# A change to a kernel

A Trainium2 kernel in raw Bass for eight cores. Each change is traced through the code before it is run; then its result is given, and at the end why.

## The inputs

From the reference program:

~~~python
kernel_name = 'mk_decoder_postln_d1_seqx_r4_c0ace6'
~~~

The reference program's inputs, by name, type and shape, before any split over the cores:

~~~text
x: float32 [4, 512, 256]
ctx_512: float32 [4, 1024, 128]
L0_attn_Wq: float32 [256, 1024]
L0_attn_Wk: float32 [256, 1024]
L0_attn_Wv: float32 [256, 1024]
L0_attn_Wo: float32 [1024, 256]
L0_attn_bo: float32 [256]
L0_xattn_Wk: float32 [256, 256]
L0_xattn_bk: float32 [256]
L0_xattn_Wq: float32 [256, 256]
L0_xattn_bq: float32 [256]
L0_xattn_Wv: float32 [256, 256]
L0_xattn_bv: float32 [256]
L0_xattn_Wck: float32 [128, 256]
L0_xattn_bck: float32 [256]
L0_xattn_Wcq: float32 [256, 256]
L0_xattn_bcq: float32 [256]
L0_xattn_Wcv: float32 [128, 256]
L0_xattn_bcv: float32 [256]
L0_xattn_Wp: float32 [256, 256]
L0_xattn_bp: float32 [256]
L0_ffn_w1: float32 [1024, 256]
L0_ffn_conv_w: float32 [1024, 1, 3]
L0_ffn_conv_b: float32 [1024]
L0_ffn_w2: float32 [256, 1024]
~~~

## The kernel

This version passes the check below. Parts that the changes do not touch are left out, as marked.

~~~python
from contextlib import ExitStack
import concourse.bass as bass
import numpy as np
from concourse import mybir
ALU = mybir.AluOpType
ACT = mybir.ActivationFunctionType
AX = mybir.AxisListType
F32 = mybir.dt.float32
F32R = mybir.dt.float32r
BF16 = mybir.dt.bfloat16
F16 = mybir.dt.float16
CORES = 8
P = 128
B, S, D = 4, 512, 256
CTX, CD = 1024, 128
H = 16
TT = S // P
KT = D // P
# ... lines 19 to 43 left out
BOTH = 2
# ... lines 45 to 50 left out
QUAD = 4
# ... lines 52 to 58 left out
def owners(units, who):
    count, out = {}, []
    for n in range(units):
        w = who(n)
        count[w] = count.get(w, 0) + 1
        out.append((w, count[w]))
    return out
def wide_blocks(u):
    return [(j, qt, c + (qt - j) * P) for j, c in WIDE_UNITS[u] for qt in range(j, TT)]
# ... lines 68 to 77 left out
def second_steps():
    steps = []
    for q in range(QUADS):
# ... lines 81 to 86 left out
        for near, p, u in order:
            steps.append(Step(len(steps), near, p, u))
# ... lines 89 to 91 left out
for _q in range(QUADS):
    _pairs = (2 * _q, 2 * _q + 1)
    GROUPS2 += [(False, (p,)) for p in _pairs] if _q in SINGLE_QUADS else [(False, _pairs)]
    GROUPS2.append((True, _pairs))
FIRST = [min(s.t for s in STEPS if s.near == near and s.pair in pairs) for near, pairs in GROUPS2]
GROUP_OF = {(near, p): g for g, (near, pairs) in enumerate(GROUPS2) for p in pairs}
LAST_OF, LAST_IN_SET, FIRST_IN_SET = {}, {}, {}
for _s in STEPS:
    LAST_OF[_s.near, _s.pair] = _s.t
    LAST_IN_SET[_s.set] = _s.t
    FIRST_IN_SET.setdefault(_s.set, _s.t)
TICKS = len(STEPS) + LAG
SLOT_ORDER = [(near, p) for near, pairs in GROUPS2 for p in pairs]
CLEARED = {one: n + 1 for n, one in enumerate(one for one in SLOT_ORDER if one[1] >= RING2)}
# ... lines 106 to 112 stand in the diff
    near, pairs = GROUPS2[g]
    if near:
        return ([("near_b", g, p, ab) for p in pairs for ab in range(BOTH)] + [("near_a", g, ab) for ab in range(BOTH)]
                + [("halo", g, 0)])
    return ([("cross", g, p, ab, tile, half) for p in pairs for tile in range(2) for half in range(2) for ab in range(BOTH)]
            + [("halo", g, half) for half in range(2)])
HALO_ITEM = 2 * QUAD
def turn_items(g):
    pairs = GROUPS2[g][1]
    first, many = BOTH * (pairs[0] % 2), BOTH * len(pairs)
    tiles = [[QUAD * tile + n for n in range(first, first + many)] for tile in range(2)]
    return ([tiles[0] + tiles[1]] if len(pairs) == 1 else tiles) + [[HALO_ITEM]]
def side_schedule():
    at = {}
    def put(t, unit):
        at.setdefault(t, []).append(unit)
    units = []
    for g in range(len(GROUPS2)):
        turn = FIRST[g] - TURN_AHEAD
        turns = [("turn", g, part) for part in range(len(turn_items(g)))]
# ... lines 133 to 136 left out
        for n, unit in enumerate(turns):
            put(turn + n, unit)
        units += [(unit, turn - TURN_LAG) for unit in group_units(g)]
# ... lines 140 to 148 left out
    for n, unit in enumerate(LATE_UNITS):
        put(quiet + n, unit)
    for quad in range(QUADS):
        for near in (False, True):
            c, half = divmod(quad, 2)
            t = LAST_IN_SET[2 * quad + int(near)] + LAG + 3
            if c > 0:
                t = max(t, FINISH_EARLY[near] + 3)
            put(t, ("join", near, c, half))
            if half == 1:
                FINISH.setdefault(FINISH_EARLY[near] if c == 0 else TICKS + int(near), []).append((near, c))
    order = [unit for t in sorted(at) for unit in at[t]]
    return order, at
# ... lines 162 to 168 stand in the diff
KEPT_AT = {unit: n + 1 for n, unit in enumerate(BY_ACT_SIDE)}
SIDE_TICKS = max(max(SIDE_AT), TICKS + 1) + 1
SIDE_OWN = owners(len(SIDE), lambda n: "act" if SIDE[n] in KEPT_AT else "dve")
def last_turn(g):
    return ("turn", g, len(turn_items(g)) - 1)
def last_halo(g):
# ... lines 175 to 187 stand in the diff
    out, turn = [], 0
# ... lines 189 to 194 stand in the diff
    return out
BANK2 = banks2()
BEFORE2 = [max((m for m in range(n) if BANK2[m] == BANK2[n]), default=None) for n in range(len(UNITS2))]
WIDE_TURNS = {(6, 1): 0, (7, 1): 1, (10, 1): 2, (11, 1): 3, (14, 1): 4, (15, 1): 5}
STAGED = [unit for unit in UNITS2 if unit[0] in ("q", "k", "cq", "ck")]
COLS = {"q": 0, "k": 1, "cq": 2, "ck": 3}
def decoder_layer(nc, a, out):
    ctx = ExitStack()
    with ctx:
        def sb(name, shape, dt, scope=ctx):
            return scope.enter_context(nc.sbuf_tensor(name, shape, dt))
        def sem(name):
            return ctx.enter_context(nc.semaphore(name))
# ... lines 208 to 213 left out
        own_mask = sb("own_mask", [P, TT, MASKED], F32R)
        halo_mask = sb("halo_mask", [P, TT, P], F32R)
        own = sb("own", [P, TT, NQ], F32)
        join = sb("join", [P, 2, P], F32)
        halo_valid = sb("halo_valid", [P, 1], F32)
        eps = sb("eps", [P, 1], F32)
# ... lines 220 to 234 left out
        xs = sb("xs", [P, TT, D], F32)
        x1 = xs
        xt = sb("xt", [P, KT, S], F32)
# ... lines 238 to 242 left out
        ct = sb("ct", [P, CTX], F32, wroom)
# ... lines 244 to 248 left out
        x2 = sb("x2", [P, 3, D], F32)
        x1_own = x2
        stats = sb("stats", [P, TT, 6], F32)
        mv = sb("mv", [P, TT, 2], F32)
        sd = sb("sd", [P, TT], F32)
        rstd = sb("rstd", [P, TT], F32)
# ... lines 255 to 261 left out
        mx = sb("mx", [P, GRP, TT], F32)
        halo_q = sb("halo_q", [P, 2 * RING2, P], F32R)
        nmx = sb("nmx", [P, GRP, 2, TT], F32R)
        nm = sb("nm", [2 * TT, GRP, P], F32R)
        rec = sb("rec", [P, 2, TT], F32)
# ... lines 267 to 279 left out
        y1t = sb("y1t", [P, 8, S], F32, arena)
# ... lines 281 to 283 left out
        wx = {n: sb(n, [P, KT, D], F32, arena) for n in ("wxq", "wxk", "wxv", "wxcq", "wxp")}
        wx["wxck"] = sb("wxck", [P, D], F32, arena)
        wx["wxcv"] = sb("wxcv", [P, D], F32, arena)
# ... lines 287 to 312 left out
        v64 = sb("v64", [P, H, TT, 193], BF16, vroom)
        vroom.close()
        vroom = ExitStack()
        v16 = sb("v16", [P, H, TT, V2], F32, vroom)
        vc16 = sb("vc16", [P, H, CTX // P, V2], F32, vroom)
        vroom.close()
        v_held = sb("v_held", [P, H * TT * 193], BF16)
# ... lines 320 to 323 left out
        own_mask_in = sb("own_mask_in", [P, TT, MASKED], F32, sroom)
        halo_mask_in = sb("halo_mask_in", [P, TT, P], F32, sroom)
# ... lines 326 to 348 left out
        y1 = sb("y1", [P, TT, H * DH1], F32, yroom)
# ... lines 350 to 354 left out
        yt = sb("yt", [P, KT, NQ], F32, yroom)
        yt_halo = sb("yt_halo", [P, KT, P], F32, yroom)
        yroom.close()
        y_held = sb("y_held", [P, TT * H * DH1], F32)
        del y_held
        ps = ctx.enter_context(nc.psum_tensor("ps", [P, 4, BANK], F32))
        ps_s = ctx.enter_context(nc.psum_tensor("ps_s", [P, 2, BANK], F32))
        ps_o = ctx.enter_context(nc.psum_tensor("ps_o", [P, 2, BANK], F32))
        staged = {("ck", 0): st_ck0, ("ck", 1): st_ck1, ("k", 0): st_k0, ("k", 1): st_k1,
                  ("q", 0): st_q0, ("q", 1): st_q1, ("cq", 0): st_cq0, ("cq", 1): st_cq1}
# ... lines 365 to 370 stand in the diff
        p1, p1_act, p1_dve = sem("p1"), sem("p1_act"), sem("p1_dve")
        v_a, v_b, v_c = sem("v_high"), sem("v_mid"), sem("v_low")
        qk_hi, slots_ready, x_bo = sem("qk_high"), sem("slots_ready"), sem("x_plus_bo")
        loaded = [sem(f"wide_loaded{s}") for s in range(GRP)]
        second_loaded = [sem(f"wide_second_loaded{s}") for s in range(GRP)]
        max_rows = [sem(f"wide_max_rows{s}") for s in range(GRP)]
        row_ready, row_read = sem("wide_row_ready"), sem("wide_row_read")
        maxed, max_turned, max_kept = sem("wide_maxed"), sem("wide_max_turned"), sem("wide_max_kept")
        scored, exped = sem("wide_scored"), sem("wide_exped")
        split_v, split_p = sem("wide_split_by_vector"), sem("wide_split_by_pool")
        summed, stored = sem("wide_summed"), sem("wide_stored")
        own2 = [("act", BY_ACT2.index(unit) + 1) if unit in BY_ACT2 else ("dve", BY_DVE2.index(unit) + 1)
                for unit in UNITS2]
        y_turned, y1t_kept, halo_spread = sem("y1_turned_early"), sem("y1t_kept_early"), sem("halo_spread")
        p2, p2_act, p2_dve = sem("p2"), sem("p2_act"), sem("p2_dve")
        st_hi, st_lo = sem("stage_high"), sem("stage_low")
        ln_var, ln_sd = sem("ln_var"), sem("ln_sd")
        x1_done = sem("x1_done")
        slots_set, v_ones = sem("slots_set"), sem("v_ones")
        head_loaded = [[sem(f"{kind}_loaded{s}") for s in range(RING2)] for kind in ("cross", "near")]
        side_ready, side_read = sem("side_ready"), sem("side_read")
        own_maxed, side_kept = sem("own_maxed"), sem("side_kept")
        halo_set, rows_cleared = sem("halo_set"), sem("rows_cleared")
        own_scored, own_exped = sem("own_scored"), sem("own_exped")
        own_summed, sums_kept, y_done = sem("own_summed"), sem("sums_kept"), sem("y_done")
        N3 = 16
        own3 = owners(N3, lambda n: "act" if n in (2, 3, 4, 14) else "dve")
        p3, p3_act, p3_dve = sem("p3"), sem("p3_act"), sem("p3_dve")
        d1_done, xq_done, diag_done = sem("d1_done"), sem("xq_done"), sem("diag_done")
        mid, conved, silued, absed, largest_in = (sem(n) for n in ("mid_tap", "conved", "silued", "absed", "largest_in"))
        h_scaled, hq_done, out_done = sem("h_scaled"), sem("hq_done"), sem("out_done")
# ... lines 402 to 412 left out
        def unit_bank(n):
            b = BANK2[n]
            return ps[:, b, :] if b < 4 else first_side_bank(b - 4)
        def first_side_bank(b):
            return ps_s[:, b, :] if b < 2 else ps_o[:, 3 - b, :]
        def v_dst(m):
            t = vc16 if m < 4 else v16
            at = 2 * (m if m < 4 else m - 4)
            return t[:, :, at:at + 2, 0:DH2].rearrange("p h t d -> p t h d")
# ... lines 422 to 425 left out
        def stage_of(m):
            which, c, half = STAGED[m]
            first, width = (0, NQ) if which in ("q", "cq") else (half * S, S)
# ... lines 429 to 437 left out
        def staged_bank(m):
            return unit_bank(AT2[STAGED[m]])
# ... lines 440 to 442 left out
        def _(eng):
# ... lines 444 to 453 left out
            for n, name in enumerate(("L0_attn_bo", "L0_xattn_bp")):
                setup.append((rows[:, n, :], a[name].partition_broadcast(P)))
            for n, name in enumerate(("L0_xattn_bq", "L0_xattn_bk", "L0_xattn_bcq", "L0_xattn_bck", "L0_xattn_bv",
                                      "L0_xattn_bcv")):
                setup.append((cols[:, n, :], a[name].rearrange("(c p) -> p c", p=P)))
# ... lines 459 to 469 left out
            def max_row(s):
                to = qk2[WIDE_MAX_ROW:WIDE_MAX_ROW + 2, s, 1, :]
                eng.dma_start(to.bitcast(F32).rearrange("r (a n) -> r a n", a=TT), nm[:, s, :].bitcast(F32))\
# ... lines 473 to 482 left out
            for g in range(GROUPS):
                for i in range(GRP):
                    if g + 1 < GROUPS:
                        eng.wait_ge(scored, (g * GRP + i + 1) * WIDE_U)
                        eng.wait_ge(p1_dve, 8 + 2 * (2 * (g + 1) + i % 2 + 1))
                        load_qk(i, g + 1)
                    if g * GRP + i + 2 < H:
                        eng.wait_ge(max_kept, g * GRP + i + 3)
                        max_row((i + 2) % GRP)
                    if g + 1 < GROUPS:
                        load_second(i, g + 1)
                    if (g, i) == (GROUPS - 1, 0):
                        eng.dma_start(cs[:], a["ctx_512"].rearrange("a (t p) d -> p (a t) d", p=P)).then_inc(c_in, 16)
                    if (g, i) == (GROUPS - 1, 1):
# ... lines 497 to 503 stand in the diff
            def staged_until(which, c):
                eng.wait_ge(st_lo, max(m for m, unit in enumerate(STAGED) if unit[0:2] == (which, c)) + 1)
            def load_keys(near, p):
                c, first = divmod(BOTH * p * DH2, P)
                src, to = staged["k" if near else "ck", c][first:first + BOTH * DH2], keys_of(near, p)
                for rows, part in ((slice(0, MIXED), src), (slice(MIXED, STACK), src[:, 0, :])):
                    eng.dma_start(to[rows, :].bitcast(F32), part.bitcast(F32)).then_inc(head_loaded[near][p % RING2], 16)
            def load_q(near, p):
                for ab in range(BOTH):
                    c, first = divmod((BOTH * p + ab) * DH2, P)
                    src, to = staged["q" if near else "cq", c][first:first + DH2], qpad_of(near, p, ab)
# ... lines 515 to 520 left out
            staged_until("ck", 0)
            for p in range(RING2):
                load_keys(False, p)
            staged_until("cq", 0)
# ... lines 525 to 545 left out
        def _(eng):
# ... lines 547 to 550 left out
            def turn(bank, src, n=4):
# ... lines 552 to 568 left out
            def turn_max(n):
# ... lines 570 to 574 left out
                elif n - 4 < 2 * (8 - EARLY):
                    eng.wait_ge(p1_dve, 8 + 2 * EARLY + n - 3)
                elif sum(1 for head, _ in WIDE_TURNS if head + 1 < n):
                    eng.wait_ge(y1t_kept, sum(1 for head, _ in WIDE_TURNS if head + 1 < n))
                eng.transpose(ps[0:2 * TT, 3, 0:P], nmx[:, n % GRP, :, :].bitcast(F32).rearrange("p r t -> p (r t)"),
# ... lines 580 to 624 left out
            for n in range(10):
                free(own1, n, p1_act, p1_dve)
                bank = bank1(n)
                if n < 2:
                    eng.wait_ge(x_in, 16)
                    mm = turn(bank, lambda t: xs[:, t, n * P:(n + 1) * P])
                else:
# ... lines 632 to 635 left out
                    for kt in range(KT):
                        mm = eng.matmul(bank, xt[:, kt, t * P:(t + 1) * P], wv[:, kt, half * 512:half * 512 + 512],
# ... lines 638 to 655 left out
            def project(n, bank):
                c, which = divmod(n - 10, 2)
                w = wk if which else wq
                for kt in range(KT):
                    mm = eng.matmul(bank, w[:, kt, c * P:(c + 1) * P], xt[:, kt, :],
# ... lines 661 to 678 left out
            def between(n, u):
# ... lines 680 to 682 left out
                elif u == 1 and 2 <= n < 2 + 2 * (8 - EARLY):
                    eng.wait_ge(max_kept, n + 2)
                    project(N1 + n - 2, ps[:, 3, :])
                elif (n, u) in WIDE_TURNS:
# ... lines 687 to 689 left out
                    turn(ps[:, 3, :], lambda t: y1[:, t, c * P:(c + 1) * P]).then_inc(y_turned, 1)
# ... lines 691 to 706 left out
            def unit2(n):
                kind, *what = UNITS2[n]
                if BEFORE2[n] is not None:
                    who, count = own2[BEFORE2[n]]
                    eng.wait_ge(p2_act if who == "act" else p2_dve, count)
                product2(kind, what, unit_bank(n)).then_inc(p2, 1)
            def product2(kind, what, bank):
                if kind == "ct":
                    if what[0] == 0:
                        eng.wait_ge(row_read, H * WIDE_R)
                        eng.wait_ge(max_kept, H)
                        eng.wait_ge(y1t_kept, len(WIDE_TURNS))
                        eng.wait_ge(c_in, 16)
                    mm = turn(bank, lambda t: cs[:, 4 * what[0] + t, :])
                elif kind == "y":
                    eng.wait_ge(stored, H)
                    mm = turn(bank, lambda t: y1[:, t, what[0] * P:(what[0] + 1) * P])
                elif kind == "out":
                    if what[0] == 0:
                        emptied(("y", 7))
                        eng.wait_ge(wo_in, 16)
                    for t in range(2):
                        at = 2 * what[0] + t
                        for c in range(8):
                            mm = eng.matmul(bank[:, t * D:(t + 1) * D], y1t[:, c, at * P:(at + 1) * P], wo[:, c, :],
                                            start=(c == 0), stop=(c == 7))
# ... lines 733 to 739 stand in the diff
                elif kind == "cv":
                    for t in range(2):
                        at = 2 * what[0] + t
                        mm = eng.matmul(bank[:, t * D:(t + 1) * D], ct[:, at * P:(at + 1) * P], wx["wxcv"][:, :],
                                        start=True, stop=True)
                elif kind == "xo":
                    if what[0] == 0:
                        eng.wait_ge(x1_done, 1)
                    for t in range(TT):
                        mm = eng.matmul(bank[:, 0:NQ], x1[:, t, what[0] * P:(what[0] + 1) * P], own[:, t, :],
                                        start=(t == 0), stop=(t == TT - 1))
# ... lines 751 to 756 stand in the diff
                        mm = eng.matmul(bank[:, 0:src.shape[1]], wx["wx" + kind][:, kt, what[0] * P:(what[0] + 1) * P], src,
                                        start=(kt == 0), stop=(kt == KT - 1))
                elif kind == "v":
                    for t in range(2):
                        at = 2 * (what[0] - 4) + t
                        for kt in range(KT):
                            mm = eng.matmul(bank[:, t * D:(t + 1) * D], xt[:, kt, at * P:(at + 1) * P],
                                            wx["wxv"][:, kt, :], start=(kt == 0), stop=(kt == KT - 1))
                elif what[0] == 0:
                    for x, (c0, c1) in enumerate(TILE_COLS):
# ... lines 767 to 773 left out
            def emptied(unit):
                who, count = own2[AT2[unit]]
                eng.wait_ge(p2_act if who == "act" else p2_dve, count)
            for n in range(AT2["v", 4]):
                unit2(n)
            def keys(j, n=P):
                return slice(j * P, j * P + n)
            def side(n):
                kind, *what = SIDE[n]
# ... lines 783 to 786 left out
                if SIDE[n] in LATE_UNITS:
                    product2(kind, what, bank).then_inc(side_ready, 1)
                    return
                if kind in ("turn", "join"):
                    if kind == "turn":
                        g, part = what
# ... lines 793 to 800 left out
                    else:
                        near, c, half = what
# ... lines 803 to 807 left out
                g = what[0]
# ... lines 809 to 818 left out
                if kind == "cross":
                    p, ab, tile, half = what[1:]
                    c0, c1 = TILE_COLS[tile]
                    head_in(p)
                    mm = eng.matmul(bank, qpad_of(near, p, ab)[:, c0:c1], keys_of(near, p)[:, keys(half * TT, S)],
                                    start=True, stop=True)
                elif kind == "near_b":
                    p, ab = what[1:]
# ... lines 827 to 831 left out
                elif kind == "near_a":
                    ab = what[1]
# ... lines 834 to 840 left out
                else:
                    half = what[1]
                    eng.wait_ge(halo_set, SLOT_ORDER.index((near, pairs[-1])) + 1)
                    for p in pairs:
                        mm = eng.matmul(bank, halo_q[:, RING2 * int(near) + p % RING2, :],
                                        keys_of(near, p)[:, keys(half * TT, S)], start=(p == pairs[0]),
# ... lines 847 to 882 left out
                    first = s.u == 0 and x == 0
                    last = s.u == (NEAR_UNITS if s.near else CROSS_UNITS) - 1 and x == len(s.pieces) - 1
                    mm = eng.matmul(ps_o[V2 * strip:V2 * strip + V2, 0, q0:q0 + w], v,
                                    probs[:, s.t % PRING, ab, c:c + w], start=first, stop=last, skip_group_check=True)
                mm.then_inc(own_summed, 1)
            def keep_awake(n, bank):
                for _ in range(n):
                    eng.matmul(bank, identb[:, :], w1t[:, 0, 0:BANK], start=True, stop=True)
            eng.wait_ge(slots_set, 2)
            eng.wait_ge(v_ones, 1)
# ... lines 893 to 912 stand in the diff
                    own_weigh(k - 1)
            for tick in range(TICKS, SIDE_TICKS):
                sides(tick)
            def project(n, c):
                for x in range(2 if n == 0 else 1):
                    lhs = yt_halo[:, c, :] if n else yt[:, c, TILE_COLS[x][0]:TILE_COLS[x][1]]
                    mm = eng.matmul(out_bank(n, x), lhs, wx["wxp"][:, c, :], start=(c == 0), stop=(c == KT - 1))
                return mm
            eng.wait_ge(own_exped, len(STEPS))
            eng.wait_ge(y_done, 2)
            for n in range(2):
                project(n, 0)
            keep_awake(9, ps_o[:, 0, :])
            for n in range(N3):
                keep_awake(AWAKE.get(n, 0), ps_o[:, 0, :])
# ... lines 928 to 933 left out
                elif n in (2, 14):
                    eng.wait_ge(diag_done, 1 if n == 2 else 2)
                    tiles = 3 if n == 2 else 2
                    mm = eng.matmul(bank[:, 0:tiles * P], ones[:, :], diag[:, 0:tiles, :], start=True, stop=True)
                elif n < 5:
# ... lines 939 to 942 left out
                elif n < 13:
# ... lines 944 to 948 left out
                elif n == 13:
                    eng.wait_ge(largest_in, HC)
                    mm = turn(bank, lambda t: hmax[:, t * P:(t + 1) * P], 2)
                else:
                    for part in range(2):
                        eng.wait_ge(hq_done, part + 1)
                        for t in range(2):
                            for c in range(4 * part, 4 * part + 4):
                                mm = eng.matmul(ps[:, 2 + t, 0:D], hq[:, c, t * P:(t + 1) * P], w2t[:, c, :],
                                                start=(c == 0), stop=(c == HC - 1))
                mm.then_inc(p3, 1)
            eng.wait_ge(p3_dve, 12)
        @block.scalar
# ... lines 962 to 970 stand in the diff
            def v_part(v, at, src, done):
                t, half = divmod(v, 2)
                eng.activation(v64[:, 8 * half:8 * half + 8, t, at:at + 64], src.rearrange("p (h d) -> p h d", d=64),
                               ACT.Copy).then_inc(done, 1)
            for v in range(9):
                if v < 8:
                    eng.wait_ge(p1, 3 + v)
                    v_part(v, 0, bank1(v + 2), v_a)
                if v:
                    eng.wait_ge(p1_dve, v)
# ... lines 981 to 998 left out
            for t in range(H * WIDE_U):
# ... lines 1000 to 1008 left out
                elif u == 1 and 2 <= n < 2 + 2 * (8 - EARLY):
                    qk_high(2 * EARLY + n - 2, ps[:, 3, :])
                elif (n, u) in WIDE_TURNS:
# ... lines 1012 to 1014 left out
            def stage_hi(m):
                which, c, half = STAGED[m]
                w = NQ if which in ("q", "cq") else S
                eng.wait_ge(p2, AT2[STAGED[m]] + 1)
                eng.activation(stage_of(m)[:, 0, :], staged_bank(m)[:, 0:w], ACT.Identity,
                               bias=cols[:, COLS[which], c:c + 1]).then_inc(st_hi, 1)
            def copy2(unit, dst, w):
                n = AT2[unit]
                eng.wait_ge(p2, n + 1)
                eng.activation(dst, unit_bank(n)[:, 0:w], ACT.Copy).then_inc(p2_act, 1)
# ... lines 1025 to 1034 stand in the diff
            for n in range(KT):
                copy2(("xt", n), xt[:, n, :], S)
            for m in range(5, len(STAGED)):
                stage_hi(m)
            def keep_sums(which):
                eng.wait_ge(own_summed, LAST_IN_SET[which] // UNIT_STEPS + 1)
                eng.activation(sums[:, which, :], ps_o[:, 0, 0:NQ], ACT.Copy).then_inc(sums_kept, 1)
            def keep_side(unit):
                eng.wait_ge(side_ready, SIDE_INDEX[unit] + 1)
                bank = side_bank(SIDE_INDEX[unit])
                if unit[0] == "turn":
# ... lines 1046 to 1048 left out
            def keep_turn(bank, g, part):
# ... lines 1050 to 1053 left out
                if items == [HALO_ITEM]:
                    at = BOTH * (pairs[0] % 2)
                    from_halo = bank[STACK:ROWS2, 0:4 * QUAD].rearrange("p (n x) -> p n x", x=4)
                    op = eng.activation(rows[:, :, P:P + 4], from_halo[:, at:at + many, :], ACT.Copy)
# ... lines 1058 to 1073 left out
            for t in range(SIDE_TICKS):
                if t < len(STEPS):
                    s = STEPS[t]
                    eng.wait_ge(own_scored, s.t + 1)
                    if s.t >= PRING:
                        eng.wait_ge(own_summed, (s.t - PRING) // UNIT_STEPS + 1)
                    w = s.width
                    eng.activation(probs[:, s.t % PRING, :, 0:w], score_bank(s)[:, :, 0:w], ACT.Exp, scale=SCALE2)\
                       .then_inc(own_exped, 1)
                if kept < 2 * QUADS and LAST_IN_SET[kept] + LAG + 1 == t:
                    keep_sums(kept)
                    kept += 1
                for unit in SIDE_AT.get(t, []):
# ... lines 1087 to 1093 stand in the diff
                return eng.activation(dst[:, P:P + 4], src[:, 2 * P:3 * P:32], ACT.Copy)
            eng.wait_ge(d1_done, 1)
            for t in range(3):
                op = eng.activation(diag[:, t, :], ident[:, :], ACT.Copy, scale=d1[:, t:t + 1])
            op.then_inc(diag_done, 1)
            eng.wait_ge(p3, 3)
            natural(tokscale[:, :], bank2(2)[:, 0:3 * P]).then_inc(p3_act, 1)
            for n in (3, 4):
                eng.wait_ge(p3, n + 1)
                natural(xqt[:, n - 3, :], bank2(n).bitcast(BF16)[:, 0:3 * P]).then_inc(p3_act, 1)
# ... lines 1104 to 1108 left out
                eng.wait_ge(silued, c + 1)
                if c > 1:
                    eng.wait_ge(largest_in, c - 1)
                eng.activation(habs[:, c % 2, :], ht[:, c, :], ACT.Abs).then_inc(absed, 1)
            for c in range(HC):
                eng.wait_ge(p3_dve, 3 + c)
                eng.activation(runs_of(conv[:, c % 2, :]), hpad[:, c % 3, :, 1:1 + P], ACT.Identity,
                               bias=convb[:, c:c + 1], scale=convw[:, c, 1:2]).then_inc(mid, 1)
                if c:
                    silu(c - 1)
# ... lines 1119 to 1125 stand in the diff
        def _(eng):
            eng.memset(eps[:, :], EPS)
            eng.memset(mx_half[:], 0.0)
            eng.memset(mx_parts[:].bitcast(F32), 0.0)
            eng.drain()
            def row_max(n, r):
                eng.wait_ge(row_ready, n * WIDE_R + r + 1)
                s = n % GRP
                for qt, bank, c in WIDE_ROW_UNITS[r]:
                    op = eng.tensor_reduce(mx[:, s, qt:qt + 1], ps[:, bank, c:c + P * (qt + 1)], AX.X, ALU.max)
                op.then_inc(row_read, 1)
                if r == WIDE_R - 1:
                    eng.drain()
                    eng.tensor_scalar(nmx[:, s, 0, :], mx[:, s, :], -1.0, None, ALU.mult)
                    eng.drain()
# ... lines 1141 to 1143 left out
            def keep_max(n):
                eng.wait_ge(max_turned, n + 1)
                eng.tensor_copy(nm[:, n % GRP, :], ps[0:2 * TT, 3, 0:P]).then_inc(max_kept, 1)
# ... lines 1147 to 1152 left out
            def store(n):
                eng.wait_ge(summed, (n + 1) * WIDE_U)
                o = ps_o[:, n % 2, 0:TT * 65].rearrange("p (t c) -> p t c", c=65)
                eng.reciprocal(rec[:, n % 2, :], o[:, :, 64])
                eng.drain()
                h = wide_head(n // GRP, n % GRP)
                eng.tensor_tensor(y1[:, :, h * DH1:(h + 1) * DH1], o[:, :, 0:DH1],
                                  rec[:, n % 2, :].unsqueeze(2).broadcast_to([P, TT, DH1]), ALU.mult)\
                   .then_inc(stored, 1)
            def unit(t):
                n, u = divmod(t, WIDE_U)
                if u in WIDE_BY_VECTOR:
                    split(n, u)
                if u == 1 and 2 <= n < 2 + 2 * (8 - EARLY):
                    qk_low(2 * EARLY + n - 2, ps[:, 3, :])
                if u == 0 and n + 2 < H:
                    row_max(n + 2, 1)
                if u == 2 and n + 3 < H:
# ... lines 1171 to 1187 stand in the diff
            def scales(src, tiles, n, out_scale):
                eng.tensor_scalar(mc[:, 0:tiles], src, 1e-5, 1.0 / 127.0, ALU.max, ALU.mult)
                eng.drain()
                eng.reciprocal(inv[:, 0:tiles], mc[:, 0:tiles])
                eng.tensor_scalar(out_scale[:, 0:tiles], mc[:, 0:tiles], wscale[:, n:n + 1], None, ALU.mult)
                eng.drain()
            for v in range(8):
                if v in (4, 6):
                    n, w = (v - 4) // 2, (w1n, w2n)[(v - 4) // 2]
                    eng.wait_ge(i_weights, 32)
# ... lines 1198 to 1208 left out
            eng.drain()
            eng.reciprocal(winv[:, :], wscale[:, :])
            eng.drain()
            def quantise(n, step):
# ... lines 1213 to 1215 left out
                elif step == 1:
# ... lines 1217 to 1219 left out
                eng.drain()
# ... lines 1221 to 1243 left out
            def full(unit):
                n = AT2[unit]
                eng.wait_ge(p2, n + 1)
                return unit_bank(n)
            def stage_lo(m):
                which, c, half = STAGED[m]
                w = NQ if which in ("q", "cq") else S
                eng.wait_ge(st_hi, m + 1)
                eng.scalar_tensor_tensor(out=stage_of(m)[:, 1, :], in0=staged_bank(m)[:, 0:w],
                                         scalar=cols[:, COLS[which], c:c + 1],
                                         in1=stage_of(m)[:, 0, :].bitcast(F32), op0=ALU.add, op1=ALU.subtract)\
                   .then_inc(p2_dve, 1)
                eng.drain().then_inc(st_lo, 1)
            def v_keep(m):
                unit = ("cv" if m < 4 else "v", m)
                eng.tensor_copy(v_dst(m), full(unit).rearrange("p (t h d) -> p t h d", t=2, d=DH2)).then_inc(p2_dve, 1)
# ... lines 1260 to 1274 stand in the diff
                v_keep(m)
            stage_lo(4)
            v_keep(2)
            stage_lo(5)
            v_keep(3)
            for m in (6, 7, 8):
                stage_lo(m)
            def finish_maxima(g):
                halves = mx_half[:, 0], mx_half[:, 0 if GROUPS2[g][0] else 1]
                high, low = (mx_parts[:, g % 2, STACK + x::2] for x in range(2))
                eng.drain()
                eng.tensor_tensor(mx_own[:], *halves, ALU.max)
                eng.tensor_tensor(high, *halves, ALU.max)
                eng.drain()
                eng.tensor_tensor(low, mx_own[:], high.bitcast(F32), ALU.subtract).then_inc(own_maxed, 1)
            def side(n):
                kind, *what = SIDE[n]
# ... lines 1292 to 1295 left out
                if kind == "cross":
                    g, p, ab, tile, half = what
                    at = QUAD * tile + BOTH * (p % 2) + ab
                    op = eng.tensor_reduce(mx_half[:, half, at:at + 1], bank, AX.X, ALU.max)
                elif kind == "own":
                    t0, t1 = ((0, 2), (2, 3))[what[0]]
                    op = eng.tensor_tensor(x1_own[:, t0:t1, :], bank[:, 0:(t1 - t0) * D].rearrange("p (t d) -> p t d", d=D),
                                           rows[:, 1, :].unsqueeze(1).broadcast_to([P, t1 - t0, D]), ALU.add)
                elif kind == "near_b":
                    g, p, ab = what
                    at = QUAD + BOTH * (p % 2) + ab
                    op = eng.tensor_reduce(mx_half[:, 0, at:at + 1], bank, AX.X, ALU.max)
                elif kind == "near_a":
                    op = eng.tensor_reduce(mx_half[:, 0, what[1]:QUAD:BOTH], bank.rearrange("p (x n) -> p x n", x=BOTH),
                                           AX.X, ALU.max)
                else:
                    op = eng.tensor_reduce(mx_half[:, what[1], HALO_ITEM:HALO_ITEM + 1], bank, AX.X, ALU.max)
                op.then_inc(side_read, 1)
                if kind == "halo" and SIDE[n] == last_halo(what[0]):
                    finish_maxima(what[0])
            def finish(near, c):
                rec = rec_own[:, int(near), :]
                eng.wait_ge(side_kept, KEPT_AT["join", near, c, 1])
                eng.reciprocal(rec, rec)
                eng.drain()
# ... lines 1321 to 1323 left out
                eng.tensor_tensor(y_near[:], y_near[:], rec, ALU.mult)
                eng.drain()
                eng.scalar_tensor_tensor(out=yt[:, c, :], in0=y_near[:], scalar=cols[:, 4, c:c + 1], in1=yt[:, c, :],
                                         op0=ALU.add, op1=ALU.add)
                eng.drain()
                eng.tensor_copy(yt_halo[:, c, :].rearrange("p (x n) -> p x n", x=4),
                                yt[:, c, P:P + 4].unsqueeze(2).broadcast_to([P, 4, 32])).then_inc(y_done, 1)
            def sides(t):
                for one in SIDE_AT.get(t, []):
                    side(SIDE_INDEX[one])
# ... lines 1334 to 1345 stand in the diff
                eng.wait_ge(p3, n + 1)
# ... lines 1347 to 1353 stand in the diff
            scales(am[:, :], 3, 0, d1)
            eng.tensor_tensor(d1[:, 2:3], d1[:, 2:3], halo_valid[:, :], ALU.mult).then_inc(d1_done, 1)
            for t in range(3):
                eng.tensor_scalar(tq[:, t, :], x2[:, t, :], inv[:, t:t + 1], ROUND, ALU.mult, ALU.add)
            eng.drain()
            eng.tensor_scalar(tq[:], tq[:], ROUND + 127, ROUND - 128, ALU.min, ALU.max)
            eng.drain()
            eng.tensor_scalar(xq[:], tq[:], ROUND, None, ALU.subtract).then_inc(xq_done, 1)
            def scale(c):
                eng.wait_ge(p3, 6 + c)
# ... lines 1364 to 1379 left out
            for c in range(HC + 2):
# ... lines 1381 to 1387 left out
                eng.drain()
# ... lines 1389 to 1393 left out
            eng.drain()
# ... lines 1395 to 1399 left out
            for part in range(2):
# ... lines 1401 to 1404 left out
                eng.drain()
                if part == 1:
                    eng.wait_ge(h_scaled, 1)
                eng.tensor_scalar(h, h, ROUND, ROUND + 127, ALU.add, ALU.min)
                eng.drain()
                eng.tensor_scalar(hq[:, 4 * part:4 * part + 4, :], h, ROUND - 128, ROUND, ALU.max, ALU.subtract)\
                   .then_inc(hq_done, 1)
            eng.wait_ge(p3, 16)
            for t in range(2):
                op = eng.scalar_tensor_tensor(out=x2[:, t, :], in0=ps[:, 2 + t, 0:D], scalar=d2[:, t:t + 1],
# ... lines 1415 to 1421 stand in the diff
            for t in (ident, identb):
                eng.memset(t[:, :], 0.0)
            for t in (ones, mask_q, mask_k):
                eng.memset(t[:, :], 1.0 if t is ones else 0.0)
            eng.drain()
            for t in (ident, identb):
                eng.affine_select(out=t[:, :], in_=t[:, :], compare_op=ALU.not_equal, fill=1.0, base=0,
                                  pattern=[[-1, P]], channel_multiplier=1)
            eng.affine_select(out=mask_q[:, :], in_=mask_q[:, :], compare_op=ALU.is_ge, fill=NEG, base=0,
                              pattern=[[-1, P]], channel_multiplier=1)
            eng.affine_select(out=mask_k[:, :], in_=mask_k[:, :], compare_op=ALU.is_ge, fill=NEG, base=0,
                              pattern=[[1, P]], channel_multiplier=-1)
            eng.drain()
            eng.tensor_copy(identr[:, :], ident[:, :])
            eng.drain().then_inc(i_consts, 1)
# ... lines 1437 to 1445 left out
            eng.drain()
            eng.memset(qk2[64:96, :, 1, :].bitcast(F32), 0.0)
            eng.memset(qk2[64:128, :, 0, :].bitcast(F32), 1.0)
            eng.drain().then_inc(slots_ready, 1)
# ... lines 1450 to 1454 left out
            eng.tensor_tensor(xs[:], xs[:], rows[:, 0, :].unsqueeze(1).broadcast_to([P, TT, D]), ALU.add)\
# ... lines 1456 to 1468 left out
            eng.drain().then_inc(slots_set, 1)
            for t in (keys_c, keys_n):
                eng.memset(t[STACK:P].bitcast(F32), -1.0)
            eng.drain().then_inc(slots_set, 1)
            for t in (vc16, v16):
                eng.memset(t[:, :, :, DH2:V2], 1.0)
            eng.drain().then_inc(v_ones, 1)
            for kt in range(KT):
                eng.wait_ge(p2_act, own2[AT2["xo", kt]][1])
                eng.tensor_copy(xh[:, kt, :].rearrange("p (x n) -> p x n", x=4),
                                xo[:, kt, P:P + 4].unsqueeze(2).broadcast_to([P, 4, 32])).then_inc(halo_spread, 1)
            def spread_halo(near, p):
                s = p % RING2
                if p >= RING2:
                    eng.wait_ge(own_scored, LAST_OF[near, p - RING2] + 1)
                    eng.drain()
                    eng.memset((qpad_n if near else qpad_c)[STACK:P, BOTH * s:BOTH * s + BOTH, :].bitcast(F32), 0.0)
                    eng.drain().then_inc(rows_cleared, 1)
# ... lines 1487 to 1500 left out
SHAPES = {
# ... lines 1502 to 1507 left out
    'own': (S, NQ), 'own_mask': (P, TT, MASKED), 'halo_mask': (P, TT, P), 'join': (P, 2, P),
    'halo_valid': (P, 1),
}
def build_program():
    nc = bass.Bass("TRN2", target_bir_lowering=False)
    aps = {n: nc.dram_tensor(f"in_{n}", shape, F32, kind="ExternalInput").ap() for n, shape in SHAPES.items()}
    out = nc.dram_tensor("out_y", (2 * P, D), F32, kind="ExternalOutput").ap()
    decoder_layer(nc, aps, out)
    return nc
def constants(half):
# ... lines 1518 to 1526 left out
    own_mask = np.zeros((P, TT, MASKED), np.float32)
    halo_mask = np.zeros((P, TT, P), np.float32)
    for j in range(TT):
# ... lines 1530 to 1543 left out
def kernel(**inputs):
# ... lines 1545 to 1550 left out
    for core in range(CORES):
        b, half = divmod(core, 2)
        maps.append(dict(weights, **told[half], in_x=np.ascontiguousarray(x[b:b + 1]),
# ... lines 1554 to 1556 left out
    for core in range(CORES):
# ... lines 1558 to 1561 left out
~~~

## The check

Each version is built for the chip and then run in the instruction-level simulator with its race detector on. The run must end, and the outputs must be finite and agree with the reference within bounds. A version can fail by a data race, a semaphore race, a deadlock, NaN or inf, wrong values, a read of memory that it has not written, or a refusal by the build. The simulator fills memory that was never written with NaN and refuses most reads of bytes that still belong to an earlier tile.

## Change 1, to the kernel above

~~~diff
--- before.py
+++ after.py
@@ -106,7 +106,6 @@
 TURN_AHEAD = 5
 TURN_LAG = 3
 FINISH_EARLY = {False: 61, True: 64}
-REST = 2
 LATE_UNITS = [("own", 0), ("own", 1)]
 FINISH = {}
 def group_units(g):
@@ -162,7 +161,7 @@
 SIDE, SIDE_AT = side_schedule()
 SIDE_INDEX = {unit: n for n, unit in enumerate(SIDE)}
 FIRST_SIDES = SIDE_INDEX["turn", 0, 0]
-V_AT = (8, FIRST_SIDES)
+V_AT = FIRST_SIDES
 SIDE_BANK = [n % 4 if n < FIRST_SIDES else n % 3 for n in range(len(SIDE))]
 SIDE_BEFORE = [max((m for m in range(n) if SIDE_BANK[m] == SIDE_BANK[n]), default=None) for n in range(len(SIDE))]
 BY_ACT_SIDE = [unit for unit in SIDE if unit[0] in ("join", "turn")]
@@ -175,13 +174,13 @@
     return ("halo", g, 0 if GROUPS2[g][0] else 1)
 for _g in range(2, len(GROUPS2)):
     assert SIDE_INDEX[last_turn(_g - 2)] < SIDE_INDEX[last_halo(_g)]
-UNITS2 = [("ct", 0), ("ct", 1), ("y", 6), ("y", 7), ("ck", 0, 0), ("ck", 0, 1), ("out", 0), ("out", 1),
+UNITS2 = [("ct", 0), ("ct", 1), ("y", 6), ("y", 7), ("out", 0), ("ck", 0, 0), ("ck", 0, 1), ("out", 1),
           ("ck", 1, 0), ("ck", 1, 1), ("cv", 0), ("cv", 1), ("cv", 2), ("cv", 3), ("xo", 0), ("xo", 1), ("cq", 0, 0),
           ("xt", 0), ("xt", 1), ("k", 0, 0), ("q", 0, 0), ("cq", 1, 0),
           ("k", 1, 0), ("q", 1, 0), ("v", 4), ("v", 5)]
 AT2 = {unit: n for n, unit in enumerate(UNITS2)}
 BY_ACT2 = [("ct", 0), ("ct", 1), ("y", 6), ("xo", 0), ("xo", 1), ("xt", 0), ("xt", 1)]
-BY_DVE2 = [("y", 7), ("ck", 0, 0), ("ck", 0, 1), ("out", 0), ("out", 1), ("ck", 1, 0), ("ck", 1, 1), ("cv", 0), ("cv", 1),
+BY_DVE2 = [("y", 7), ("out", 0), ("ck", 0, 0), ("ck", 0, 1), ("out", 1), ("ck", 1, 0), ("ck", 1, 1), ("cv", 0), ("cv", 1),
            ("cq", 0, 0), ("cv", 2), ("k", 0, 0), ("cv", 3), ("q", 0, 0), ("cq", 1, 0), ("k", 1, 0), ("q", 1, 0),
            ("v", 4), ("v", 5)]
 def banks2():
@@ -189,6 +188,8 @@
     for kind, *what in UNITS2:
         if kind == "cv":
             out.append(4 + what[0])
+        elif kind == "v":
+            out.append(what[0] - 2)
         else:
             out.append(turn % 4)
             turn += 1
@@ -365,6 +366,7 @@
         i_loads, i_weights, i_consts, i_sums, i_total = (sem(n) for n in ("i_loads", "i_weights", "i_consts", "i_sums", "i_total"))
         i_wq, i_turned, i_kept, i_masks = sem("i_wq"), sem("i_turned"), sem("i_kept"), sem("i_masks")
         x_in, c_in, wo_in, w_in, wx_in, wv_in = sem("x_in"), sem("c_in"), sem("wo_in"), sem("w_in"), sem("wx_in"), sem("wv_in")
+        wxc_in = sem("wxc_in")
         y_out = sem("y_out")
         N1 = 10 + 2 * EARLY
         own1 = owners(N1, lambda n: "act" if n < 2 else "dve")
@@ -497,7 +499,7 @@
                         break
             eng.dma_start(wo[:], a["L0_attn_Wo"].rearrange("(c p) n -> p c n", p=P)).then_inc(wo_in, 16)
             for n, name in (("wxck", "L0_xattn_Wck"), ("wxcv", "L0_xattn_Wcv")):
-                eng.dma_start(wx[n][:], a[name]).then_inc(wx_in, 16)
+                eng.dma_start(wx[n][:], a[name]).then_inc(wxc_in, 16)
             for n, name in (("wxcq", "L0_xattn_Wcq"), ("wxk", "L0_xattn_Wk"), ("wxq", "L0_xattn_Wq"),
                             ("wxv", "L0_xattn_Wv"), ("wxp", "L0_xattn_Wp")):
                 eng.dma_start(wx[n][:], a[name].rearrange("(k p) n -> p k n", p=P)).then_inc(wx_in, 16)
@@ -733,7 +735,7 @@
                 elif kind == "ck":
                     if what == [0, 0]:
                         emptied(("ct", 1))
-                        eng.wait_ge(wx_in, 7 * 16)
+                        eng.wait_ge(wxc_in, 2 * 16)
                     c, half = what
                     mm = eng.matmul(bank, wx["wxck"][:, c * P:(c + 1) * P], ct[:, half * S:half * S + S],
                                     start=True, stop=True)
@@ -751,6 +753,8 @@
                 elif kind == "xt":
                     mm = turn(bank, lambda t: x1[:, t, what[0] * P:(what[0] + 1) * P])
                 elif kind in ("cq", "k", "q"):
+                    if (kind, what[0]) == ("cq", 0):
+                        eng.wait_ge(wx_in, 5 * 16)
                     emptied(("xt", 1) if kind == "k" else ("xo", 1))
                     for kt in range(KT):
                         src = xt[:, kt, :] if kind == "k" else xo[:, kt, :]
@@ -893,20 +897,18 @@
             eng.wait_ge(i_masks, 2)
             emptied(("cv", 3))
             for n, unit in enumerate(SIDE_AT[-1]):
-                if n == V_AT[0]:
+                if n == V_AT:
                     unit2(AT2["v", 4])
-                if n == V_AT[1]:
-                    unit2(AT2["v", 5])
                 side(n)
-                if unit == ("turn", 0, 0):
-                    emptied(("q", 1, 0))
-                    emptied(("xt", 1))
-                if n >= FIRST_SIDES:
-                    keep_awake(REST, unit_bank(AT2["q", 1, 0]))
-            emptied(("v", 5))
+            emptied(("cq", 1, 0))
+            emptied(("xt", 1))
             for tick in range(TICKS):
                 if tick < len(STEPS):
+                    if tick == 1:
+                        emptied(("v", 5))
                     own_score(STEPS[tick])
+                if tick == 0:
+                    unit2(AT2["v", 5])
                 sides(tick)
                 k, late = divmod(tick - LAG + 1, UNIT_STEPS)
                 if late == 0 and k > 0:
@@ -962,9 +964,9 @@
         def _(eng):
             def table_for(func):
                 eng.activation(unused[:, :], eps[:, :], func)
-            def norm_sd(n, tiles):
+            def norm_sd(n, t0, t1):
                 eng.wait_ge(ln_var, n)
-                eng.activation(sd[:, 0:tiles], mv[:, 0:tiles, 1], ACT.Sqrt, bias=eps[:, 0:1]).then_inc(ln_sd, 1)
+                eng.activation(sd[:, t0:t1], mv[:, t0:t1, 1], ACT.Sqrt, bias=eps[:, 0:1]).then_inc(ln_sd, 1)
             for n in range(2):
                 eng.wait_ge(p1, n + 1)
                 eng.activation(xt[:, n, :], bank1(n), ACT.Copy).then_inc(p1_act, 1)
@@ -1025,10 +1027,13 @@
             for n in range(2):
                 copy2(("ct", n), ct[:, n * S:n * S + S], S)
             copy2(("y", 6), y1t[:, 6, :], S)
-            for m in range(4):
+            table_for(ACT.Sqrt)
+            norm_sd(1, 0, 2)
+            for m in range(3):
                 stage_hi(m)
-            norm_sd(1, TT)
+            norm_sd(2, 2, TT)
             table_for(ACT.Exp)
+            stage_hi(3)
             for n in range(KT):
                 copy2(("xo", n), xo[:, n, :], NQ)
             stage_hi(4)
@@ -1087,7 +1092,7 @@
                     if unit in KEPT_AT:
                         keep_side(unit)
             assert kept == 2 * QUADS
-            norm_sd(2, 3)
+            norm_sd(3, 0, 3)
             table_for(ACT.Silu)
             def natural(dst, src):
                 eng.activation(tiles_of(dst), src[:, 0:2 * P].rearrange("p (s n) -> p s n", s=2), ACT.Copy)
@@ -1119,7 +1124,7 @@
             silu(HC - 1)
             eng.wait_ge(p3, 15)
             eng.activation(tokscale[:, 0:2 * P], bank2(14)[:, 0:2 * P], ACT.Copy).then_inc(p3_act, 1)
-            norm_sd(3, 2)
+            norm_sd(4, 0, 2)
             eng.wait_ge(out_done, 1)
             eng.dma_start(out.rearrange("(t p) d -> p t d", p=P), x2[:, 0:2, :]).then_inc(y_out, 16)
         @block.vector
@@ -1171,17 +1176,17 @@
                     row_max(n + 3, 0)
                 if u == 2 and n + 2 < H:
                     keep_max(n + 2)
-            def norm(x, tiles, nth):
-                for t in range(tiles):
+            def norm(x, t0, t1, nth):
+                for t in range(t0, t1):
                     eng.bn_stats(stats[:, t, :], x[:, t, :])
                 eng.drain()
-                for t in range(tiles):
+                for t in range(t0, t1):
                     op = eng.bn_aggr(mv[:, t, :], stats[:, t, :])
                 op.then_inc(ln_var, 1)
                 eng.wait_ge(ln_sd, nth)
-                eng.reciprocal(rstd[:, 0:tiles], sd[:, 0:tiles])
+                eng.reciprocal(rstd[:, t0:t1], sd[:, t0:t1])
                 eng.drain()
-                for t in range(tiles):
+                for t in range(t0, t1):
                     op = eng.tensor_scalar(x[:, t, :], x[:, t, :], mv[:, t, 0:1], rstd[:, t:t + 1],
                                            ALU.subtract, ALU.mult)
                 return op
@@ -1260,15 +1265,17 @@
             bank = full(("y", 7))
             eng.tensor_copy(y1t[:, 7, :], bank).then_inc(p2_dve, 1)
             eng.tensor_tensor(cols[:, 4, :], cols[:, 4, :], cols[:, 5, :], ALU.add)
-            for m in range(2):
-                stage_lo(m)
             eng.wait_ge(x_bo, 1)
             for n in range(2):
                 bank = full(("out", n))
                 eng.tensor_tensor(x1[:, 2 * n:2 * n + 2, :], bank.rearrange("p (t d) -> p t d", t=2),
                                   xs[:, 2 * n:2 * n + 2, :], ALU.add).then_inc(p2_dve, 1)
-            eng.drain()
-            norm(x1, TT, 1).then_inc(x1_done, 1)
+                eng.drain()
+                op = norm(x1, 2 * n, 2 * n + 2, n + 1)
+                if n == 0:
+                    for m in range(2):
+                        stage_lo(m)
+            op.then_inc(x1_done, 1)
             for m in (2, 3):
                 stage_lo(m)
             for m in range(2):
@@ -1334,12 +1341,11 @@
                 for what in FINISH.get(t, []):
                     finish(*what)
             for n, unit in enumerate(SIDE_AT[-1]):
-                if n == V_AT[0]:
+                if n == V_AT:
                     stage_lo(9)
+                    v_keep(4)
                 side(n)
-                if unit == ("turn", 0, 0):
-                    for m in (4, 5):
-                        v_keep(m)
+            v_keep(5)
             for tick in range(SIDE_TICKS):
                 sides(tick)
             for n, (t0, t1) in ((0, (0, 2)), (1, (2, 3))):
@@ -1347,7 +1353,7 @@
                 src = ps[:, 1:2, 0:D] if n else ps[:, 2:4, 0:D]
                 eng.tensor_tensor(x2[:, t0:t1, :], src, x1_own[:, t0:t1, :], ALU.add).then_inc(p3_dve, 1)
             eng.drain()
-            norm(x2, 3, 2)
+            norm(x2, 0, 3, 3)
             eng.drain()
             eng.tensor_reduce(am[:, :], x2[:], AX.X, ALU.max, apply_absolute_value=True)
             eng.drain()
@@ -1415,7 +1421,7 @@
                                               in1=x2[:, t, :], op0=ALU.mult, op1=ALU.add)
             op.then_inc(p3_dve, 1)
             eng.drain()
-            norm(x2, 2, 3).then_inc(out_done, 1)
+            norm(x2, 0, 2, 4).then_inc(out_done, 1)
             eng.drain()
         @block.gpsimd
         def _(eng):
~~~

### Trace

Step 1. The diff, in order.
- `REST` goes. `V_AT` becomes the single index `FIRST_SIDES`.
- `UNITS2` and `BY_DVE2`: `("out", 0)` moves ahead of the two `("ck", 0, *)` units.
- `banks2`: v units get banks 2 and 3.
- New semaphore `wxc_in` covers the wxck and wxcv loads. Unit `ck 0 0` waits for 32 on it, and `("cq", 0)` waits for `wx_in` at 80.
- PE side loop: v 4 is issued at `V_AT`, v 5 in tick 0, and `emptied(("v", 5))` comes at tick 1. The keep_awake calls go. The waits on q 1 0 and xt 1 become waits on cq 1 0 and xt 1.
- `norm_sd` and `norm` take t0, t1. The first norm is split in two, so the ln counts grow to 4.
- ACT: Sqrt work is placed between copies and `stage_hi`.
- DVE: the order of out, norm, stage_lo and v_keep changes.

Step 2. Banks and predecessors. The new indices are ct0=0, ct1=1, y6=2, y7=3, out0=4, ck00=5, ck01=6, out1=7, ck10=8, ck11=9, cv 10..13, xo 14 and 15, cq00=16, xt 17 and 18, k00=19, q00=20, cq10=21, k10=22, q10=23, v4=24, v5=25. Banks are ct0 0, ct1 1, y6 2, y7 3, out0 0, ck00 1, ck01 2, out1 3, ck10 0, ck11 1, xo 2 and 3, cq00 0, xt 1 and 2, k00 3, q00 0, cq10 1, k10 2, q10 3, v4 2, v5 3. So out0's `BEFORE2` is ct0, where the old order (out0 at index 6, bank 2) gave y6.

Step 3. DVE counts against `BY_DVE2`. Execution gives y7 1, out0 2, ck00 3, ck01 4, out1 5, ck10 6, ck11 7, cv0 8, cv1 9, cq00 10, cv2 11, k00 12, cv3 13, q00 14, cq10 15, k10 16, then at `V_AT` q10 17 and v4 18, and after the loop v5 19. The list has the same order, so every `emptied` count names its own unit.

Step 4. Does out0 still wait for everything it reads? It reads `y1t[:, c, ...]` for c in 0..7 and `wo`.
- Chunks 0..5: `eng.wait_ge(y1t_kept, len(WIDE_TURNS))` in unit ct0 covers them on PE.
- Chunk 7: `emptied(("y", 7))` waits for `p2_dve` at 1, which is attached to the DVE copy into `y1t[:, 7, :]`.
- Chunk 6: ACT writes it with `copy2(("y", 6), y1t[:, 6, :], S)`, which raises `p2_act` to 3. The PE waits up to out0 are listed next.

Step 5. Units 0..3 each are first in their bank, so no `BEFORE2` wait exists for them. Unit 4 waits `p2_act` at 1 (ct0), then in `product2` `p2_dve` at 1, then `wo_in` at 16. None reaches `p2_act` 3. In the old order the bank wait of out0 was on y6, that is `p2_act` 3, and this was what ordered chunk 6. Now ck01 carries that wait in bank 2, two units after out0.

Step 6. Can another path order it? The DVE y7 copy waits only in `full`, on `p2` at 4, a PE count. The printed DVE code before that copy takes no wait on ACT's y6. `wo_in` comes from a DMA placed in the queue after the wide loop; its printed surroundings wait on `scored`, `p1_dve` and `max_kept`, none of which follows `p2_act`. `emptied(("ct", 1))` would give only 2, and sits in ck00 after out0. ACT being in order does not help PE. So PE's matmul with c=6 reads `y1t[:, 6, 0:128]`, and later `128:256`, with no edge from ACT's write.

Step 7. Is the overlap plausible in time too? ACT does ct0, ct1 and y6 one after the other, each 512 columns, while DVE does only y7. PE may proceed once ct0 and y7 are done. ACT may well still be writing chunk 6. The engines are independent apart from semaphores (the Trainium skill, "Trainium Architecture — The Big Picture"), so the access is unordered in any case.

Step 8. Weights. `wxc_in` gets two increments of 16, and the wait is for the full 32. wxcq, wxk, wxq, wxv and wxp make five, total 80, waited for at unit 16 before k, q and v. cv reads wxcv after ck00's wait. Full counts are used, as partial ones say nothing about landed data.

Step 9. Split norm. DVE norm n=0 raises `ln_var` to 1 after bn_aggr of tiles 0 and 1. ACT answers with `norm_sd(1, 0, 2)` before any `stage_hi`. DVE then does `stage_lo(0)` and `stage_lo(1)`, which need `st_hi` 1 and 2. ACT does m 0..2, where m=2 needs unit 8, whose bank 0 needs out0 (DVE 2). Then `norm_sd(2, 2, TT)` meets `ln_var` 2 and `stage_hi(3)` follows. Later calls use 3 and 4 on both sides. No cycle. `x1_done` is on the last op of tile 3. The tile 0 and 1 writes are earlier on the same engine, with drains between.

Step 10. v units. v4 waits for k10 (16), which DVE reaches before its side loop. DVE at `V_AT` needs `st_hi` 10 and `p2` 25, both issued before PE's `side(V_AT)`. v5 waits for 17. DVE's `v_keep(5)` needs `p2` 26, given after `own_score(STEPS[0])`. PE waits for 19 at tick 1. This closes if step 0's scores use banks 0 and 1 only; `score_bank` is left out. cq10 at 15 implies q00 at 14, so those two banks are free. The full waits of `own_score` are left out as well.

Step 11. Weighing. Deadlock, counts and the norm split show nothing wrong on the printed lines. The one fault is the loss of the y6 order: out0 on PE reads `y1t[:, 6, :]` while ACT's copy into it is ordered only by `p2_act` 3, which no PE wait before out0 asks for. It exists on every schedule, so the race detector is expected to report it before any value is compared.

Verdict before the run: it fails with a data race (chance of passing: 4 in 100).

### Result

The version failed with a data race.

~~~text
RaceCondition: Single-core race (core 0)
READ(y1t) without proper synchronization with prior op WRITE(y1t) which is Activation instruction #99, but this READ is only synchronized with Activation instructions through #97.
Prior Instruction I-3507 : ACT Activation out=[dt.float32@y1t_set+3072:[[4096, 128], [1, 512]]] in=[dt.float32@ps_set+1024:[[2048, 128], [1, 512]], 0, 1, 0] func=ActivationFunctionType.Copy  update:S[p2_act]++1
Current Instruction I-1866 :  PE Matmult out=[dt.float32@ps_set:[[2048, 128], [1, 256]]] in=[dt.float32@wo_set+1536:[[2048, 128], [1, 256]], dt.float32@y1t_set+3072:[[4096, 128], [1, 128]]] start_tensor_calc=False stop_tensor_calc=False tile_size=(128, 128) tile_position=(0, 0) 
~~~

## Trying a fix

Steps 5 and 6 found this. ACT #99 is `copy2(("y", 6), ...)`: input at bank 2, output at 3072 = 6 × 512. The PE read is `out 0`, t=0, c=6, writing bank 0. #97 is the `ct 0` copy, `p2_act` 1; chunk 6 needs `p2_act` 3.

~~~diff
--- before.py
+++ after.py
@@ -726,4 +726,5 @@
                 elif kind == "out":
                     if what[0] == 0:
+                        emptied(("y", 6))
                         emptied(("y", 7))
                         eng.wait_ge(wo_in, 16)
~~~

`emptied(("y", 6))` makes PE wait for `p2_act` at 3 before any `out` matmul, which covers both `out` units. ACT reaches that count from `p2` at 3, raised by units 0 to 2 already issued, so no cycle arises and no count moves. The remaining risk is a second fault behind the first: the `v 5` placement rests on left-out `score_bank` and `side_bank`, and the split norm has not yet run to its end. Chance of passing: 86 in 100.

The patched version passed the check.

The run confirms that one wait on y 6 ends the race and that no second fault reaches the check; the patched version was not run on a chip. The patch cures the fault. It holds all of `out` 0, though only the matmuls with c = 6 read chunk 6. The forecast's doubt about `score_bank` and `side_bank` concerned left-out lines.

## Why change 1 failed

The rule is that engines run in parallel and synchronize only through semaphores, as the Trainium skill's "Trainium Architecture — The Big Picture" states, so a read of what another engine wrote needs a wait, or a chain of waits, that leads back to the completion of that write. Here no chain does. Before change 1 the bank wait of `("out", 0)`, index 6 in bank 2, fell on y 6 and protected the read by accident of bank numbering. A chip could read stale or partly written chunk 6, though no run on a chip is shown.

The trace in hindsight. The forecast was right. Steps 4 and 5 decided it, and they hold: chunk 6 is written by ACT at `p2_act` 3, and the waits before `out` 0's matmuls do not reach that count. Step 6 leaned on a DMA order whose lines are partly left out, and step 10 on the left-out `score_bank` and `own_score` waits. The message settles step 6: the read was reported as unordered with the `wo_in` wait in place. The patched version passes with step 10's places untouched, which closes that doubt for the check only.

To carry over. When units are reordered and banks are dealt in turn, list for each moved unit which reads and writes were ordered only by its old bank's predecessor wait, and find for each, under the new order, a wait or a chain of waits that leads back to the access it must follow.
